# A change to a kernel

A Trainium2 kernel in raw Bass. Each change is traced through the code before it is run; then its result is given, and at the end why.

## The inputs

From the reference program:

~~~python
kernel_name = 'mk_decoder_postln_d1_seqx_r8_4365b9'
~~~

The reference program's inputs, by name, type and shape:

~~~text
x: float32 [8, 128, 128]
ctx_1024: float32 [8, 77, 128]
L0_attn_w_qkv: float32 [128, 3072]
L0_attn_w_conv: float32 [16, 1, 13, 1]
L0_attn_w_fc: float32 [1024, 128]
L0_attn_b_fc: float32 [128]
L0_ffn_gate_w: float32 [128, 8]
L0_ffn_w1: float32 [8, 128, 512]
L0_ffn_b1: float32 [8, 512]
L0_ffn_w2: float32 [8, 512, 128]
L0_ffn_b2: float32 [8, 128]
~~~

## The kernel

This version passes the check below. Parts that the changes do not touch are left out, as marked.

~~~python
from contextlib import ExitStack
import concourse.bass as bass
from concourse import mybir
F32 = mybir.dt.float32
U32 = mybir.dt.uint32
ALU = mybir.AluOpType
ACT = mybir.ActivationFunctionType
AX_X = mybir.AxisListType.X
P = 128
B, N, D = 8, 128, 128
H, DH = 16, 64
M = 32
L = N // M
ITERS = 6
K = 13
S = 77
E, F = 8, 512
FK = F // P
PAIRS = H // 2
HG = H // 4
# ... lines 21 to 26 stand in the diff
QKL_BANKS = (6, 7, 0, 1, 4, 5, 6, 7)
WT_BANKS = (4, 5, 0, 1, 6, 7)
GG_VECTOR = (5, 7, 9, 11, 13, 15)
U_VECTOR = (0, 2)
U_SCALAR = (1, 3, 4, 5, 6, 7)
GG_SCALAR = tuple(h for h in range(H) if h not in GG_VECTOR)
ROW = D + 2
# ... lines 34 to 37 left out
HB = B // 2
DE = D + E
# ... lines 40 to 47 left out
ROOT, QB, QA = cubic_factors()
def program(nc, x, ctx_in, w_qkv, w_conv, w_fc, b_fc, gate_w, w1, b1, w2, b2, out):
    ctx = ExitStack()
    with ctx:
        def sb(name, shape, dtype=F32):
            return ctx.enter_context(nc.sbuf_tensor(name, shape, dtype))
        def sem(name):
            return ctx.enter_context(nc.semaphore(name))
        banks = ctx.enter_context(nc.psum_tensor("banks", [P, 8, BANK], F32))
        bank = [banks[:, i, :] for i in range(8)]
        ident = sb("ident", [P, P])
        eye_a = sb("eye_a", [P, M])
        ones = sb("ones", [1, P])
        x_sb = sb("x_sb", [P, B, D])
        xT = sb("xT", [P, B * N])
        wqkv = sb("wqkv", [P, 3 * H * DH])
        WT = sb("WT", [P, 3, PAIRS, D])
        wfc = sb("wfc", [P, PAIRS, D])
        NV = sb("NV", [P, H, D])
        qkl = sb("qkl", [P, PAIRS, 2, B * M])
        GG = sb("GG", [P, B, 2, H, M])
        A1 = sb("A1", [P, B, H, M])
        E3 = sb("E3", [P, B, HG, N])
        E3T = sb("E3T", [P, 2, BANK])
        YT = sb("YT", [P, 2, BANK])
        A2 = sb("A2", [P, GROUPS, M])
        A2T = sb("A2T", [P, GROUPS, M])
        V = sb("V", [P, GROUPS, 2, M])
        MM = sb("MM", [P, GROUPS, 2, M])
        GB = sb("GB", [P, GROUPS, M])
# ... lines 78 to 83 stand in the diff
        xb = sb("xb", [P, B, D])
        gw = sb("gw", [P, E])
        b1T = sb("b1T", [P, E * FK])
        st = sb("st", [P, 1440])
        prio = sb("prio", [P, E])
        before = sb("before", [P, P])
# ... lines 90 to 94 left out
        slot_u = sb("slot_u", [P, B], U32)
        expert_u = sb("expert_u", [1, NB], U32)
        number_u = sb("number_u", [P, NB], U32)
        xl = E3T[:, 1, 0:B * M]
        b1n = YT[0:E * FK, 0, 0:P]
# ... lines 100 to 108 stand in the diff
        gx = v_flat[0:S, 0:1024].rearrange("p (b n) -> p b n", b=B)
        w2s = E3[:].rearrange("p b g n -> p (b g n)").rearrange("p (e k d) -> p e k d", e=E, k=FK)
        y = wqkv[:, 0:1024].rearrange("p (b d) -> p b d", b=B)
        x1 = wqkv[:, 1024:2048].rearrange("p (b d) -> p b d", b=B)
        xTn = wqkv[:, 2048:3072]
        ctxn = ctxe[:, :, 0:D]
        gwc = res[:, D:DE]
        x2e = MM[:].rearrange("p g w m -> p (g w m)")[:, 0:B * ROW].rearrange("p (b c) -> p b c", b=B)
        x2 = x2e[:, :, 0:D]
        slot_no = E3T[:].rearrange("p s c -> p (s c)")[:, 0:NS * P]
        chosen = [A1[:].rearrange("p b h m -> p (b h m)")[:, BANK * n:BANK * n + NS * P] for n in range(2, 8)]
# ... lines 120 to 124 left out
        w1b = gg_flat[:, 0:W1_SLOTS * F].rearrange("p (s f) -> p s f", s=W1_SLOTS)
        hT = gg_flat[:, 2048:2048 + 3 * F].rearrange("p (s c) -> p s c", s=3)
        yt = gg_flat[:, 4096:4096 + 4 * D].rearrange("p (s d) -> p s d", s=4)
        b2b = gg_flat[:, 5120:5120 + B2_SLOTS * D].rearrange("p (s d) -> p s d", s=B2_SLOTS)
        Q = WT[:].rearrange("p w a d -> p (w a d)")[:, 0:GROUPS * M].rearrange("p (g m) -> p g m", g=GROUPS)
# ... lines 130 to 135 left out
        ve, ac = sem("vector_step"), sem("scalar_step")
# ... lines 137 to 145 left out
        P0_mm, W0_ready = sem("P0_mm"), sem("W0_ready")
        ctxT_mm, ctxT_ready, b1T_ready = sem("ctxT_mm"), sem("ctxT_ready"), sem("b1T_ready")
        NV_mm, NV_ready = sem("NV_mm"), sem("NV_ready")
        sim1_mm, sim1_shift, exp1_done, rsum1, A1_ready = (sem("sim1_mm"), sem("sim1_shift"), sem("exp1_done"),
                                                           sem("rsum1"), sem("A1_ready"))
        sim3_mm, max3_ready, exp3_done, rsum3, attn3_ready = (sem("sim3_mm"), sem("max3_ready"), sem("exp3_done"),
# ... lines 152 to 160 stand in the diff
                                                     sem("xa_mm"))
        x2_ready, res_ready, gsum_ready, gwc_ready = sem("x2_ready"), sem("res_ready"), sem("gsum_ready"), sem("gwc_ready")
        ctxg_mm, ctxe_ready, nmr_ready = sem("ctxg_mm"), sem("ctxe_ready"), sem("nmr_ready")
        gate_scaled, gate_exp, weight_ready = sem("gate_scaled"), sem("gate_exp"), sem("weight_ready")
        counting_ready, slot_no_ready, chosen_ready, sorted_mm = (sem("counting_ready"), sem("slot_no_ready"),
# ... lines 166 to 180 left out
        padded = nc.dram_tensor("padded_taps", (H, 2 * P - 1), F32)
        xs_dram = nc.dram_tensor("sorted_tokens", (NB * P, ROW), F32)
        toeplitz = bass.AP(padded, 0, [[1, P], [2 * P - 1, H], [1, N]])
        cols = {}
        at = 0
        for name, n in (("mx2", GROUPS), ("rs2", GROUPS), ("cs", GROUPS), ("rows", GROUPS), ("peak", 2), ("pk", 2),
                        ("prod", 1), ("cinv", 1), ("c", 1), ("mx1", B * H), ("rs1", B * H), ("nm3", B * HG),
                        ("s3", B * HG), ("r3", B * HG), ("bn", 6 * NB), ("mv", 2 * NB), ("sd", NB), ("rstd", NB),
# ... lines 189 to 193 left out
                        ("slots", HB * E), ("slot", B), ("bexp", NB)):
            cols[name] = (at, n)
            at += n
        assert at <= 1440
        def stat(name, lo=0, n=None):
# ... lines 199 to 204 stand in the diff
            return list(values)
        def xa(n):
            return banks[:, XA_BANK[n]:XA_BANK[n] + 2, 0:2 * DE].rearrange("p k (b c) -> p k b c", b=2)
        def xa_of(b):
# ... lines 209 to 215 left out
        def quad(q):
            return slice(M * q, M * (q + 1))
        block = ctx.enter_context(nc.Block())
        @block.sync
        def _(sp):
# ... lines 221 to 227 left out
            sp.dma_start(bfc, b_fc.rearrange("(a d) -> a d", a=1).broadcast_to([P, D])).then_inc(in_bfc, 16)
# ... lines 229 to 232 left out
            sp.dma_start(Tt[:], toeplitz).then_inc(in_T, 16)
# ... lines 234 to 242 left out
            def second_bias(j):
                if j >= B2_SLOTS:
                    sp.wait_ge(down_read, j - B2_SLOTS + 1)
                sp.dma_start(b2b[:, j % B2_SLOTS, :], b2.rearrange("(a e) d -> a e d", a=1).broadcast_to([P, E, D])[:, experts[j], :]
# ... lines 247 to 259 left out
            for n, (lo, hi) in enumerate(LOADS):
                sp.dma_start(xs[:, lo:hi, :], slot_rows(xs_dram)[:, lo:hi, :]).then_inc(xs_loaded[n], 16)
# ... lines 262 to 269 left out
        def _(pool):
# ... lines 271 to 275 left out
            nc.gpsimd.memset(ident[:], 0.0).then_inc(zero_done, 1)
            pool.wait_ge(zero_done, 1)
            nc.gpsimd.affine_select(out=ident[:], in_=ident[:], compare_op=ALU.not_equal, fill=1.0, base=0,
# ... lines 279 to 297 left out
            first = P - 1 - K // 2
            nc.gpsimd.tensor_copy(tapr[:, first:first + K], taps[:, ::-1]).then_inc(taps_rev, 1)
            pool.wait_ge(taps_rev, 1)
            nc.gpsimd.tensor_scalar(tapr[:, P - 1:P], tapr[:, P - 1:P], 1.0, None, ALU.add).then_inc(taps_ready, 1)
            pool.wait_ge(ident_ready, 1)
            for q in range(4):
                eye = ident[quad(q), quad(q)]
                nc.gpsimd.tensor_scalar(eye_a[quad(q), :], eye, QA, None, ALU.mult).then_inc(const_ready, 1)
            pool.wait_ge(const_ready, 1 + E + 4)
            nc.gpsimd.tensor_copy(res[:, 0:D], ident[:]).then_inc(res_ready, 1)
# ... lines 308 to 311 left out
            nc.gpsimd.tensor_tensor(xb[:], x_sb[:], bfc.unsqueeze(1).broadcast_to([P, B, D]), ALU.add
                                    ).then_inc(xb_ready, 1)
            pool.wait_ge(c_ready, 1)
            for n in range(2):
                nc.gpsimd.tensor_scalar(V[:, 16 * n:16 * n + 16, 1, :], A2[:, 16 * n:16 * n + 16], stat("c"), None,
                                        ALU.mult).then_inc(W0_ready, 1)
            for b in range(B):
# ... lines 319 to 326 stand in the diff
            pool.wait_ge(counting_ready, 1)
            for n in range(NS):
                nc.gpsimd.tensor_scalar(slot_no[:, P * n:P * n + P], counting[:], float(P * n), None, ALU.add
                                        ).then_inc(slot_no_ready, 1)
            pool.wait_ge(pos_ready, 1)
            for b in range(B):
                nc.gpsimd.tensor_scalar(x2e[:, b, D + 1:ROW], stat("pos"), float(N * b) - NO_ROW, None, ALU.add
                                        ).then_inc(number_ready, 1)
            pool.wait_ge(minus_half, 1)
            def deviation(n):
                lo = HB * (n % 2)
                pool.wait_ge(var_ready, n + 1)
                nc.gpsimd.tensor_tensor(stat("rstd", lo, HB), stat("sd", lo, HB), stat("mhalf").broadcast_to([P, HB]),
                                        ALU.pow).then_inc(std_ready, 1)
            def sort_rows(n, lo, hi):
                pool.wait_ge(x2_ready, hi)
                pool.wait_ge(weight_ready, n + 1)
                pool.wait_ge(slot_ready, n + 1)
                for b in range(lo, hi):
# ... lines 346 to 361 left out
            for j in range(NB):
                if j + 1 < NB:
                    slot_deviation(j + 1)
                pool.wait_ge(number_ready, B + 1 + sum(j >= lo for lo, _ in LOADS))
                pool.wait_ge(ys_ready, j + 1)
                nc.gpsimd.indirect_dma_start(out=out.rearrange("b n d -> (b n) d"),
                                             out_offset=bass.IndirectOffsetOnAxis(number_u[:, j:j + 1], 0),
                                             in_=ys[:, j, :], in_offset=None, bounds_check=B * N - 1,
                                             oob_is_err=False).then_inc(rows_sent, 16)
        @block.tensor
        def _(pe):
            mm, tr = nc.tensor.matmul, nc.tensor.transpose
            pe.wait_ge(ident_ready, 1)
            pe.wait_ge(in_x, 16)
            for b in range(B):
                i = tr(bank[b // 4][:, P * (b % 4):P * (b % 4 + 1)], x_sb[:, b, :], ident[:])
# ... lines 378 to 412 left out
            for p in range(PAIRS):
# ... lines 414 to 420 left out
            sim2(HG - 1)
# ... lines 422 to 425 left out
            for h in range(H):
# ... lines 427 to 432 left out
                k = slice(DH * (h % 2), DH * (h % 2) + DH)
                mm(bank[(4 + h) % 8][:, 0:256], WT[k, 0, h // 2, :], qkl[k, h // 2, 1, :], start=True, stop=True)
                mm(bank[(4 + h) % 8][:, 256:512], WT[k, 1, h // 2, :], qkl[k, h // 2, 0, :],
                   start=True, stop=True).then_inc(GG_mm, 1)
            def peaks():
                pe.wait_ge(peak_ready, 1)
                for w in range(2):
                    i = tr(bank[3][0:1, P * w:P * w + P], stat("peak", w, 1), ident[:])
                i.then_inc(peak_mm, 1)
            def scale():
                pe.wait_ge(const_ready, 1)
                pe.wait_ge(cinv_ready, 1)
                mm(bank[3][:, 256:257], ones[:], stat("cinv")[0:1, :], start=True, stop=True).then_inc(c_mm, 1)
            def head_values(n, first, second):
                for p in range(4 * n, 4 * n + 4):
                    for w in range(2):
                        k = slice(DH * w, DH * w + DH)
                        c = P * (p % 4)
                        i = mm(bank[second if w else first][:, c:c + P], WT[k, 2, p, :], wfc[k, p, :],
                               start=True, stop=True)
                i.then_inc(NV_mm, 1)
            def first_contexts():
                for b in range(4):
                    i = tr(bank[0][:, S * b:S * b + S], ctxn[:, b, :], ident[0:S, 0:S])
                i.then_inc(ctxT_mm, 1)
            def small_transposes():
                for b in range(4, B):
                    tr(bank[7][:, S * (b % 4):S * (b % 4) + S], ctxn[:, b, :], ident[0:S, 0:S])
                tr(bank[7][:, 4 * S:4 * S + E * FK], b1n, ident[0:E * FK, 0:E * FK])
                pe.wait_ge(route_const, 3 + 8 + NB + E)
                pe.wait_ge(in_gate, 16)
                mm(bank[7][:, BANK - P - E:BANK - P], ones_pp[:], gw[:], start=True, stop=True)
                mm(bank[7][:, BANK - P:BANK], ones_pp[:], before[:], start=True, stop=True).then_inc(ctxT_mm, 1)
            def squares(n):
                for g in range(16 * n, 16 * n + 16):
                    for q in range(4):
# ... lines 469 to 474 stand in the diff
            head_values(0, 4, 7)
            pe.wait_ge(in_ctx, 16)
            pe.wait_ge(*GG_stored(12))
            first_contexts()
# ... lines 479 to 481 left out
            for s in range(B + 5):
                if s < B:
                    if s >= 2:
                        pe.wait_ge(sim1_shift, s - 1)
                    mm(bank[1 + s % 2][:], xTr[:, s, :], GG[:, s, 0].rearrange("p h m -> p (h m)"),
# ... lines 487 to 489 left out
                    if s >= 2:
                        pe.wait_ge(exp3_done, HG * (s - 1))
                    for g in range(HG):
                        i = mm(bank[5 + s % 2][:, N * g:N * g + N], GG[:, s, 1, 4 * g:4 * g + 4].rearrange("p h m -> p (h m)"),
                               xT[:, N * s:N * s + N], start=True, stop=True)
# ... lines 495 to 511 left out
                if 3 <= s < B + 3:
# ... lines 513 to 516 left out
                    for g in range(HG):
                        i = tr(bank[7][:, P * g:P * g + P], E3[:, b, g, :], ident[:])
                    i.then_inc(E3T_mm, 1)
                if 4 <= s < B + 4:
# ... lines 521 to 524 left out
                    mm(bank[0][:], x_sb[:, b, :], E3T[:, b % 2, :], start=True, stop=True).then_inc(YT_mm, 1)
                if s >= 5:
                    b = s - 5
                    pe.wait_ge(YT_ready, b + 1)
                    if b < 2:
                        pe.wait_ge(V_ready, 2 * (b + 1))
                    if b >= 2:
                        pe.wait_ge(R_ready, b - 1)
                    for h in range(H):
# ... lines 534 to 618 stand in the diff
                pe.wait_ge(*U_stored(b))
                for g in range(HG):
                    i = mm(bank[4 + b // 4][:, D * (b % 4):D * (b % 4) + D], CT[:, b, g, :], U[:, b, g, :],
                           start=(g == 0), stop=(g == HG - 1))
                if b % 4 == 3:
# ... lines 624 to 633 stand in the diff
                values(b)
            attention_output(4)
            attention_output(5)
            def transposed(src, ready, n, done):
                for b in halves[n]:
                    pe.wait_ge(ready, b + 1)
                    i = tr(bank[n][:, N * (b % 4):N * (b % 4) + N], src[:, b, :], ident[:])
                i.then_inc(done, 1)
            def context_scores(n):
                pe.wait_ge(x1T_ready, n + 1)
                for b in halves[n]:
                    i = mm(bank[2 + n][0:S, N * (b % 4):N * (b % 4) + N], ctxT[:, b, :], xTn[:, N * b:N * b + N],
                           start=True, stop=True)
                i.then_inc(cs_mm, 1)
            def context_gates():
                pe.wait_ge(ctxT_ready, 2)
                pe.wait_ge(gwc_ready, 1)
                for b in range(B):
                    i = mm(bank[0][0:S, E * b:E * b + E], ctxT[:, b, :], gwc, start=True, stop=True)
                i.then_inc(ctxg_mm, 1)
            def residual(n):
                pe.wait_ge(res_ready, 2)
                for b in halves[n]:
                    at, w = DE * (b % 2), DE * (2 - b % 2)
                    mm(bank[XA_BANK[n] + b % HB // 2][:, at:at + w], xTn[:, N * b:N * b + N], res[:, 0:w],
                       start=(b % 2 == 0), stop=False)
            def context_values(n):
                pe.wait_ge(gx_ready, n + 1)
                pe.wait_ge(ctxe_ready, 1)
                for b in halves[n]:
                    i = mm(xa_of(b), gx[:, b, :], ctxe[:, b, :], start=False, stop=(b % 2 == 1))
                i.then_inc(xa_mm, 1)
            width = (1 + HB) * E
            def earlier_half():
                for b in range(HB):
                    mm(bank[1][:, 0:width], ones_pp[:],
                       stat("gm0", (HB + b) * E, E).unsqueeze(1).broadcast_to([P, 1 + HB, E]), start=(b == 0), stop=False)
                pe.wait_ge(carry_ready, 1)
                mm(bank[1][:, 0:width], ones[:], stat("carry")[0:1, :], start=False, stop=False)
            def ranks(n):
                pe.wait_ge(sel_ready, n + 1)
                mm(bank[n][:, 0:width], before[:], stat(f"gm{n}", HB * E, width), start=(n == 0), stop=False)
                for k in range(1, 1 + HB):
                    i = mm(bank[n][:, 0:width], ones_pp[:], stat(f"gm{n}", (HB - k) * E, width),
                           start=False, stop=(k == HB))
                i.then_inc(rank_mm, 1)
            def sorted_cleared():
                pe.wait_ge(xs_zero, 1)
                pe.wait_ge(number_ready, B)
                for n in range(2):
                    mm(bank[2 + n][:, 0:2 * ROW], ones[:], xs[0:1, 0:2, :], start=True, stop=False)
# ... lines 685 to 716 left out
            def tokens_transposed(j):
                if j < NS:
                    pe.wait_ge(rows_stored[j // 2], 1)
                else:
                    pe.wait_ge(xs_loaded[sum(j >= lo for lo, _ in LOADS[1:])], 16)
                    pe.wait_ge(xsT_ready, j - 1)
                tr(bank[T_BANKS[j] if j < NS else 6 + j % 2][:, 0:P], xs[:, j, 0:D], ident[:]).then_inc(xsT_mm, 1)
# ... lines 724 to 756 left out
        def _(act):
            for i in range(2):
                act.wait_ge(xl_ready, i + 1)
                nc.scalar.copy(xT[:, BANK * i:BANK * (i + 1)], bank[i][:]).then_inc(xT_ready, 1)
# ... lines 761 to 766 left out
            for p in range(1, PAIRS, 2):
                act.wait_ge(qkl_mm, p + 1)
                nc.scalar.copy(qkl[:, p], bank[QKL_BANKS[p]][:].rearrange("p (w c) -> p w c", w=2)).then_inc(qkl_odd, 1)
# ... lines 770 to 776 left out
            for h in GG_SCALAR:
                act.wait_ge(GG_mm, h + 1)
                nc.scalar.copy(GG[:, :, :, h, :].rearrange("p b w m -> p w b m"),
                bank[(4 + h) % 8][:].rearrange("p (w b m) -> p w b m", w=2, b=B)).then_inc(GG_scalar, 1)
            def head_values(n, first, second):
                act.wait_ge(NV_mm, n + 1)
                nc.scalar.copy(NV[:, 8 * n:8 * n + 8:2, :], bank[first][:].rearrange("p (a d) -> p a d", a=4)
                               ).then_inc(ac, 1)
                nc.scalar.copy(NV[:, 8 * n + 1:8 * n + 8:2, :], bank[second][:].rearrange("p (a d) -> p a d", a=4)
                               ).then_inc(NV_ready, 1)
            def contexts(n):
                act.wait_ge(ctxT_mm, n + 1)
                nc.scalar.copy(ctxT[:, 4 * n:4 * n + 4, :],
                               bank[7 * n][:, 0:4 * S].rearrange("p (a s) -> p a s", a=4)).then_inc(ctxT_ready, 1)
            def small_transposes():
                contexts(1)
                nc.scalar.copy(counting[:], bank[7][:, BANK - P:BANK]).then_inc(counting_ready, 1)
                nc.scalar.mul(gwc, bank[7][:, BANK - P - E:BANK - P], -1.0 / D).then_inc(gsum_ready, 1)
                nc.scalar.copy(b1T[:], bank[7][:, 4 * S:4 * S + E * FK]).then_inc(b1T_ready, 1)
            def first_P(n):
                act.wait_ge(P0_mm, n + 1)
                act.wait_ge(c_ready, 1)
                nc.scalar.activation(V[:, 16 * n:16 * n + 16, 0, :],
                                     bank[3 + n][:].rearrange("p (g m) -> p g m", g=16),
                                     ACT.Copy, scale=stat("c")).then_inc(V_ready, 2)
            head_values(0, 4, 7)
            contexts(0)
            for s in range(B + 5):
                if 4 <= s < B + 4:
                    act.wait_ge(YT_mm, s - 3)
                    nc.scalar.copy(YT[:, (s - 4) % 2, :], bank[0][:]).then_inc(YT_ready, 1)
                if s < B:
                    act.wait_ge(sim1_shift, s + 1)
                    nc.scalar.activation(A1[:, s], A1[:, s], ACT.Exp, scale=DH ** -0.5 / L).then_inc(exp1_done, 1)
                    act.wait_ge(max3_ready, s + 1)
                    for g in range(HG):
                        nc.scalar.activation(E3[:, s, g, :], bank[5 + s % 2][:, N * g:N * g + N], ACT.Exp,
                                             bias=stat("nm3", HG * s + g, 1), scale=DH ** -0.5 / L,
                                             accum_out=stat("s3", HG * s + g, 1)).then_inc(exp3_done, 1)
# ... lines 816 to 820 left out
                if s == 3:
                    first_P(1)
                if s >= 5:
                    b = s - 5
# ... lines 825 to 846 stand in the diff
            def transposed(n, done, ready):
                act.wait_ge(done, n + 1)
                nc.scalar.copy(xTn[:, BANK * n:BANK * n + BANK], bank[n][:]).then_inc(ready, 1)
            def context_gelu(n):
# ... lines 851 to 858 left out
            def second_norm(n):
                for b in range(HB * n, HB * n + HB):
                    nc.scalar.activation(x2[:, b, :], xa_of(b)[:, 0:D], ACT.Identity, bias=stat("nmr", b, 1),
# ... lines 862 to 869 left out
            nc.scalar.copy(ctxe[:, :, D:DE], bank[0][0:S, 0:B * E].rearrange("p (b e) -> p b e", b=B)
# ... lines 871 to 883 left out
            def tokens_transposed(j):
                act.wait_ge(xsT_mm, j + 1)
                nc.scalar.copy(xsT[:, j, :], bank[T_BANKS[j] if j < NS else 6 + j % 2][:, 0:P]).then_inc(xsT_ready, 1)
            act.wait_ge(xs_cleared, 16)
            act.wait_ge(sorted_mm, 1)
            nc.scalar.copy(xs[:, 0:2, :], bank[2][:, 0:2 * ROW].rearrange("p (j c) -> p j c", j=2)).then_inc(rows_stored[0], 1)
# ... lines 890 to 907 left out
        def _(dve):
            v = nc.vector
            count = [0]
            def step(ins):
                ins.then_inc(ve, 1)
                count[0] += 1
            def settle():
                dve.wait_ge(ve, count[0])
# ... lines 916 to 922 left out
            for i in range(2):
                g = slice(16 * i, 16 * i + 16)
                ps = bank[2 + i][:].rearrange("p (g m) -> p g m", g=16)
# ... lines 926 to 928 left out
                v.tensor_tensor(A2[:, g], ps, stat("mx2", 16 * i, 16).unsqueeze(2).broadcast_to([P, 16, M]),
                                ALU.subtract).then_inc(sim2_shift, 1)
            for i in range(2):
# ... lines 932 to 937 left out
                v.tensor_tensor(A2[:, g], A2[:, g], stat("rs2", 16 * i, 16).unsqueeze(2).broadcast_to([P, 16, M]),
                                ALU.mult).then_inc(A2_ready, 1)
# ... lines 940 to 947 left out
            v.transpose(A2T[:].rearrange("p g m -> p (g m)"), A2[:].rearrange("p g m -> p (g m)")).then_inc(A2T_ready, 1)
            for h in (9, 11, 13, 15):
                GG_copy(h)
            step(v.tensor_reduce(stat("cs"), A2[:], AX_X, ALU.add))
            dve.wait_ge(A2T_ready, 1)
            step(v.tensor_reduce(stat("rows"), A2T[:], AX_X, ALU.add))
# ... lines 954 to 960 left out
            step(v.tensor_tensor(stat("prod")[0:1, :], stat("pk", 0, 1)[0:1, :], stat("pk", 1, 1)[0:1, :], ALU.mult))
            settle()
            v.reciprocal(stat("cinv")[0:1, :], stat("prod")[0:1, :]).then_inc(cinv_ready, 1)
            for s in range(B + 3):
                if s == 1:
                    dve.wait_ge(gsum_ready, 1)
                    dve.wait_ge(in_gate, 16)
                    v.tensor_tensor(gwc, gwc, gw[:], ALU.add).then_inc(gwc_ready, 1)
                if s < B:
                    ps = bank[1 + s % 2][:].rearrange("p (h m) -> p h m", h=H)
                    dve.wait_ge(sim1_mm, s + 1)
                    step(v.tensor_reduce(stat("mx1", H * s, H), ps, AX_X, ALU.max))
                    dve.wait_ge(sim3_mm, s + 1)
                    step(v.tensor_reduce(stat("nm3", HG * s, HG),
                                         bank[5 + s % 2][:].rearrange("p (g n) -> p g n", g=HG), AX_X, ALU.max))
                    settle()
                    v.tensor_tensor(A1[:, s], ps, stat("mx1", H * s, H).unsqueeze(2).broadcast_to([P, H, M]),
                                    ALU.subtract).then_inc(sim1_shift, 1)
                    v.tensor_scalar(stat("nm3", HG * s, HG), stat("nm3", HG * s, HG), -DH ** -0.5 / L, None,
                                    ALU.mult).then_inc(max3_ready, 1)
# ... lines 981 to 989 left out
                if 1 <= s < B + 1:
                    b = s - 1
                    dve.wait_ge(exp3_done, HG * (b + 1))
                    v.reciprocal(stat("r3", HG * b, HG), stat("s3", HG * b, HG)).then_inc(rsum3, 1)
                    dve.wait_ge(exp1_done, b + 1)
                    step(v.tensor_reduce(stat("rs1", H * b, H), A1[:, b], AX_X, ALU.add))
                    settle()
                    v.reciprocal(stat("rs1", H * b, H), stat("rs1", H * b, H)).then_inc(rsum1, 1)
            dve.wait_ge(route_const, 3 + 8 + NB + 1)
            step(v.tensor_reduce(stat("pos"), before[:], AX_X, ALU.add))
            settle()
# ... lines 1001 to 1034 stand in the diff
            def variance(n, rows):
                lo = HB * (n % 2)
                for b in range(lo, lo + HB):
                    step(v.bn_stats(stat("bn", 6 * b, 6), rows(b)))
                settle()
                for b in range(lo, lo + HB):
                    step(v.bn_aggr(stat("mv", 2 * b, 2), stat("bn", 6 * b, 6)))
                settle()
                v.tensor_scalar(stat("sd", lo, HB), mean_var(lo)[:, :, 1], EPS, None, ALU.add).then_inc(var_ready, 1)
            def mean_var(lo):
                return stat("mv", 2 * lo, 2 * HB).rearrange("p (b w) -> p b w", w=2)
            def first_norm(n):
                lo = HB * n
                dve.wait_ge(attn_mm, n + 1)
                step(v.tensor_tensor(y[:, lo:lo + HB, :], xb[:, lo:lo + HB, :],
                                     bank[4 + n][:].rearrange("p (b d) -> p b d", b=HB), ALU.add))
# ... lines 1051 to 1053 left out
                for b in range(lo, lo + HB):
                    v.tensor_scalar(x1[:, b, :], y[:, b, :], stat("mv", 2 * b, 1), stat("rstd", b, 1),
                                    ALU.subtract, ALU.mult).then_inc(x1_ready, 1)
# ... lines 1057 to 1061 left out
            def select(n):
                z = xa(n)[:, :, :, D:DE]
# ... lines 1064 to 1067 left out
                step(v.tensor_tensor(half("gp", n, E).rearrange("p (k b e) -> p k b e", k=2, b=2), z,
                                     half("gmx", n).rearrange("p (k b) -> p k b", k=2).unsqueeze(3).broadcast_to(pairs),
                                     ALU.subtract))
                gm = grid(stat(f"gm{n}", HB * E, HB * E))
                settle()
                step(v.scalar_tensor_tensor(out=gm, in0=grid(half("gp", n, E)), scalar=0.0,
                                            in1=prio[:].unsqueeze(1).broadcast_to(he), op0=ALU.is_ge, op1=ALU.mult))
# ... lines 1075 to 1077 left out
                v.tensor_tensor(gm, gm, half("gsm", n).unsqueeze(2).broadcast_to(he), ALU.is_equal
                                ).then_inc(sel_ready, 1)
            def second_variance(n):
                variance(2 + n, lambda b: xa_of(b)[:, 0:D])
            def shift_and_scale(n):
                dve.wait_ge(std_ready, 3 + n)
                v.tensor_tensor(grid(half("gs", n, E)), grid(half("gp", n, E)),
                                half("rstd", n).unsqueeze(2).broadcast_to(he), ALU.mult).then_inc(gate_scaled, 1)
                v.scalar_tensor_tensor(out=half("nmr", n), in0=mean_var(HB * n)[:, :, 0], scalar=-1.0,
                                       in1=half("rstd", n), op0=ALU.mult, op1=ALU.mult).then_inc(nmr_ready, 1)
            def token_weights(n):
# ... lines 1089 to 1091 left out
                v.reciprocal(x2e[:, HB * n:HB * n + HB, D], half("grs", n)).then_inc(weight_ready, 1)
# ... lines 1093 to 1111 left out
            def first_slots():
# ... lines 1113 to 1119 left out
                v.tensor_scalar(grid(stat("carry", 0, HB * E))[0:1], stat("start")[0:1, :].unsqueeze(1).broadcast_to([1, HB, E]),
                                float(P), None, ALU.mult).then_inc(carry_ready, 1)
# ... lines 1122 to 1154 left out
            def other_experts():
                n = NB - EARLY
                held = stat("mx1", 0, n * 2 * E)[0:1, :].rearrange("p (j e) -> p j e", j=n)
                first, second = stat("cum", 0, E)[0:1, :], stat("cum", E, E)[0:1, :]
# ... lines 1159 to 1202 left out
            def numbers_taken(lo, hi):
                v.tensor_scalar(number_u[:, lo:hi], xs[:, lo:hi, D + 1], NO_ROW, None, ALU.add).then_inc(number_ready, 1)
            def normed(j):
                dve.wait_ge(slot_rstd, j + 1)
                v.tensor_scalar(ys[:, j, :], yt[:, j % 4, :], stat("mv", 2 * j, 1), stat("rstd", j, 1),
                                ALU.subtract, ALU.mult).then_inc(ys_ready, 1)
# ... lines 1209 to 1214 left out
            for j in range(NB):
# ... lines 1216 to 1231 left out
                v.tensor_scalar(stat("sd", j, 1), stat("mv", 2 * j + 1, 1), EPS, None, ALU.add).then_inc(slot_var, 1)
# ... lines 1233 to 1249 left out
~~~

## The check

Each version is built for the chip and then run in the instruction-level simulator with its race detector on. The run must end, and the outputs must be finite and agree with the reference within bounds. A version can fail by a data race, a semaphore race, a deadlock, NaN or inf, wrong values, a read of memory that it has not written, or a refusal by the build. The simulator fills memory that was never written with NaN and refuses most reads of bytes that still belong to an earlier tile.

## Change 1, to the kernel above

~~~diff
--- before.py
+++ after.py
@@ -21,6 +21,11 @@
 GROUPS = B * HG
 CH = 4
 GC = GROUPS // CH
+RING = 3
+PV_BANKS = (1, 2, 5)
+QM_BANKS = (6, 7, 0)
+CT_BANK = 3
+CT_PARTS = ((0, 5), (5, 10), (10, 16))
 NB = B * N // P + E - 1
 EPS = 1e-5
 BANK = 512
@@ -78,6 +83,7 @@
         Tt = sb("Tt", [P, H, N])
         taps = sb("taps", [H, K])
         tapr = sb("tapr", [H, 2 * P - 1])
+        A1n = sb("A1n", [P, H, M])
         ctxe = sb("ctxe", [S, B, DE])
         res = sb("res", [P, 2 * DE])
         ctxT = sb("ctxT", [P, B, S])
@@ -100,9 +106,9 @@
         bfc = YT[:, 1, 0:D]
         gg_flat = GG[:].rearrange("p b w h m -> p (b w h m)")
         b1T3 = b1T[:].rearrange("p (e k) -> p e k", e=E)
-        CC = gg_flat[:, 0:4096].rearrange("p (b h m) -> p b h m", b=B, h=H)
         U = gg_flat[:, 4096:8192].rearrange("p (b g d) -> p b g d", b=B, g=HG)
         CT = A1[:].rearrange("p b h m -> p (b h m)").rearrange("p (b g n) -> p b g n", b=B, g=HG)
+        W = A2T
         xTr = GB[:].rearrange("p g m -> p (g m)").rearrange("p (b n) -> p b n", b=B)
         R = E3
         v_flat = V[:].rearrange("p g w m -> p (g w m)")
@@ -152,9 +158,9 @@
                                                               sem("rsum3"), sem("attn3_ready"))
         E3T_mm, E3T_ready, YT_mm, YT_ready = sem("E3T_mm"), sem("E3T_ready"), sem("YT_mm"), sem("YT_ready")
         R_mm, R_ready = sem("R_mm"), sem("R_ready")
-        C_mm, C_even, C_odd = sem("C_mm"), sem("C_even"), sem("C_odd")
-        CT_mm, CT_even, CT_odd = sem("CT_mm"), sem("CT_even"), sem("CT_odd")
-        PV_mm, MQ_ready, QM_mm, V_ready = sem("PV_mm"), sem("MQ_ready"), sem("QM_mm"), sem("V_ready")
+        CT_mm, CT_free = sem("CT_mm"), sem("CT_free")
+        PV_mm, MM_ready, Q_ready, QM_mm, V_ready = (sem("PV_mm"), sem("MM_ready"), sem("Q_ready"), sem("QM_mm"),
+                                                    sem("V_ready"))
         U_mm, U_vector, U_scalar = sem("U_mm"), sem("U_vector"), sem("U_scalar")
         attn_mm, var_ready, std_ready, x1_ready = sem("attn_mm"), sem("var_ready"), sem("std_ready"), sem("x1_ready")
         x1T_mm, x1T_ready, cs_mm, gx_ready, xa_mm = (sem("x1T_mm"), sem("x1T_ready"), sem("cs_mm"), sem("gx_ready"),
@@ -199,6 +205,8 @@
             a, k = cols[name]
             return st[:, a + lo:a + lo + (k if n is None else n)]
         steps = ITERS * CH
+        def ring(k):
+            return slice(GC * (k % RING), GC * (k % RING) + GC)
         def expert_numbers(engine, lo, hi):
             _, values = nc.values_load_multi_w_load_instructions(expert_u[0:1, lo:hi], engines=[engine], min_val=0,
                                                                  max_val=E - 1)
@@ -319,8 +327,11 @@
                 pool.wait_ge(rsum3, b + 1)
                 nc.gpsimd.tensor_tensor(E3[:, b], E3[:, b], stat("r3", HG * b, HG).unsqueeze(2)
                                         .broadcast_to([P, HG, N]), ALU.mult).then_inc(attn3_ready, 1)
+            for b in range(B):
                 pool.wait_ge(rsum1, b + 1)
-                nc.gpsimd.tensor_tensor(A1[:, b], A1[:, b], stat("rs1", H * b, H).unsqueeze(2)
+                if b >= 1:
+                    pool.wait_ge(CT_mm, b)
+                nc.gpsimd.tensor_tensor(A1n[:], A1[:, b], stat("rs1", H * b, H).unsqueeze(2)
                                         .broadcast_to([P, H, M]), ALU.mult).then_inc(A1_ready, 1)
             pool.wait_ge(QM_mm, steps)
             nc.gpsimd.memset(xs, 0.0).then_inc(xs_zero, 1)
@@ -469,6 +480,33 @@
                         t = A2T[quad(q), g, :]
                         i = mm(bank[3 + n][quad(q), M * (g % 16):M * (g % 16) + M], t, t, start=True, stop=True)
                 i.then_inc(P0_mm, 1)
+            def first_of(k, n, q):
+                g = GC * (k % RING) + n
+                return mm(bank[PV_BANKS[k % RING]][quad(q), 64 * n:64 * n + 64], V[quad(q), g, 0, :], V[quad(q), g],
+                          start=True, stop=True)
+            def second_of(k, n, q):
+                g = GC * (k % RING) + n
+                return mm(bank[QM_BANKS[k % RING]][quad((q + 2) % 4), 64 * n:64 * n + 64], Q[quad(q), g, :],
+                          MM[quad(q), g], start=True, stop=True)
+            def first_product(k):
+                for n in range(GC):
+                    for q in range(4):
+                        i = first_of(k, n, q)
+                i.then_inc(PV_mm, 1)
+            def both_products(k):
+                for n in range(GC):
+                    for q in range(4):
+                        i = first_of(k + 2, n, q)
+                    for q in range(4):
+                        j = second_of(k, n, q)
+                i.then_inc(PV_mm, 1)
+                j.then_inc(QM_mm, 1)
+            def convolution(lo, hi):
+                for h in range(lo, hi):
+                    i = mm(bank[CT_BANK][quad(h % 4), N * (h // 4):N * (h // 4) + N], A1n[:, h, :], Tt[:, h, :],
+                           start=True, stop=True)
+                if hi == H:
+                    i.then_inc(CT_mm, 1)
             pe.wait_ge(in_wfc, 16)
             pe.wait_ge(*GG_stored(8))
             pe.wait_ge(*GG_stored(11))
@@ -534,85 +572,38 @@
                         i = mm(bank[3 + b % 2][quad(h % 4), P * (h // 4):P * (h // 4) + P],
                                YT[:, b % 2, M * h:M * h + M], NV[:, h, :], start=True, stop=True)
                     i.then_inc(R_mm, 1)
-            def convolution(first):
-                for p in range(first, first + 4):
-                    if p >= 4:
-                        pe.wait_ge(C_even if p % 2 == 0 else C_odd, (p - 4) // 2 + 1)
-                    for w in range(2):
-                        i = mm(bank[4 + p % 4][:, 256 * w:256 * w + 256], Tt[:, 2 * p + w, :], A1[:, :, 2 * p + w, :],
-                               start=True, stop=True)
-                    i.then_inc(C_mm, 1)
+                if s == B + 1:
+                    pe.wait_ge(sim1_shift, B)
+                    pe.wait_ge(V_ready, 2)
+                    pe.wait_ge(W0_ready, 1)
+                    first_product(0)
+                    first_product(1)
             pe.wait_ge(W0_ready, 2)
             pe.wait_ge(YT_ready, B)
-            pe.wait_ge(sim1_shift, B)
             pe.wait_ge(exp3_done, HG * B)
-            pe.wait_ge(R_ready, B - 1)
             pe.wait_ge(in_T, 16)
-            pe.wait_ge(A1_ready, B)
-            def first_of(c, n, q):
-                g = GC * c + n
-                return mm(bank[c % 2][quad(q), 64 * n:64 * n + 64], V[quad(q), g, 0, :], V[quad(q), g],
-                          start=True, stop=True)
-            def second_of(c, n, q, last):
-                g, w = GC * c + n, M * last
-                return mm(bank[2 + c % 2][quad((q + 2) % 4), 64 * n + w:64 * n + 64], Q[quad(q), g, :],
-                          MM[quad(q), g, 1 if last else 0:2, :], start=True, stop=True)
-            def first_product(c):
-                for n in range(GC):
-                    for q in range(4):
-                        i = first_of(c, n, q)
-                i.then_inc(PV_mm, 1)
-            def second_product(c):
-                for n in range(GC):
-                    for q in range(4):
-                        i = second_of(c, n, q, True)
-                i.then_inc(QM_mm, 1)
-            def both_products(c, d, last):
-                for n in range(GC):
-                    for q in range(4):
-                        i = first_of(c, n, q)
-                    for q in range(4):
-                        j = second_of(d, n, q, last)
-                i.then_inc(PV_mm, 1)
-                j.then_inc(QM_mm, 1)
-            first_product(0)
-            first_product(1)
-            with pe.Fori(1, ITERS) as r:
-                for n in range(CH):
-                    pe.wait_ge(V_ready, CH * r + (n - 1))
-                    pe.wait_ge(MQ_ready, 2).then_inc(MQ_ready, -2)
-                    both_products((n + 2) % CH, n, False)
-            for n in range(CH):
-                k = steps - CH + n
-                pe.wait_ge(MQ_ready, 2).then_inc(MQ_ready, -2)
-                if n < 2:
-                    pe.wait_ge(V_ready, k + 3)
-                    both_products(n + 2, n, True)
-                else:
-                    if n == 2:
-                        pe.wait_ge(R_ready, B)
-                    convolution(4 * (n - 2))
-                    pe.wait_ge(V_ready, k + 3)
-                    second_product(n)
-            pe.wait_ge(C_even, 4)
-            pe.wait_ge(C_odd, 4)
-            for b in range(B):
-                if b >= 4:
-                    pe.wait_ge(CT_even if b % 2 == 0 else CT_odd, (b - 4) // 2 + 1)
-                for g in range(HG):
-                    i = tr(bank[4 + b % 4][:, N * g:N * g + N], CC[:, b, 4 * g:4 * g + 4].rearrange("p h m -> p (h m)"),
-                           ident[:])
-                i.then_inc(CT_mm, 1)
+            pe.wait_ge(R_ready, B - 1).then_inc(CT_free, 1)
+            with pe.Fori(1, steps // RING + 1) as r:
+                for i in range(RING):
+                    pe.wait_ge(V_ready, RING * r + i)
+                    pe.wait_ge(Q_ready, 1).then_inc(Q_ready, -1)
+                    both_products(i)
+                    if i == 0:
+                        pe.wait_ge(CT_free, 1).then_inc(CT_free, -1)
+                        pe.wait_ge(A1_ready, 1).then_inc(A1_ready, -1)
+                    convolution(*CT_PARTS[i])
             def U_stored(b):
                 if b in U_VECTOR:
                     return U_vector, U_VECTOR.index(b) + 1
                 return U_scalar, U_SCALAR.index(b) + 1
             def values(b):
+                if b == CT_BANK:
+                    pe.wait_ge(CT_free, 1)
                 if b >= 4:
                     pe.wait_ge(*U_stored(b - 4))
                 for g in range(HG):
                     for q in range(4):
-                        i = mm(bank[b % 4][quad(q), D * g:D * g + D], V[quad(q), HG * b + g, 1, :],
+                        i = mm(bank[b % 4][quad(q), D * g:D * g + D], W[quad(q), HG * b + g, :],
                                R[quad(q), b, g, :], start=True, stop=True)
                 i.then_inc(U_mm, 1)
             def attention_output(b):
@@ -624,10 +615,9 @@
                     i.then_inc(attn_mm, 1)
             halves = (range(0, B // 2), range(B // 2, B))
             pe.wait_ge(V_ready, steps + CH)
+            pe.wait_ge(R_ready, B)
             for b in halves[0]:
                 values(b)
-            pe.wait_ge(CT_even, 4)
-            pe.wait_ge(CT_odd, 4)
             for b in halves[0]:
                 attention_output(b)
             for b in halves[1]:
@@ -825,22 +815,18 @@
                     act.wait_ge(R_mm, b + 1)
                     nc.scalar.copy(R[:, b], bank[3 + b % 2][:].rearrange("p (g d) -> p g d", g=HG)).then_inc(R_ready, 1)
             for k in range(steps):
-                c, last = k % CH, k >= steps - CH
-                if k >= steps - 2:
-                    for p in (1, 3) if k == steps - 2 else (5, 7):
-                        act.wait_ge(C_mm, p + 1)
-                        nc.scalar.copy(CC[:, :, 2 * p:2 * p + 2].rearrange("p b h m -> p h b m"),
-                                       bank[4 + p % 4][:].rearrange("p (h b m) -> p h b m", h=2, b=B)
-                                       ).then_inc(C_odd, 1)
                 act.wait_ge(QM_mm, k + 1)
-                ps = bank[2 + c % 2][:].rearrange("p (g w m) -> p g w m", g=GC, w=2)
-                if last:
-                    nc.scalar.mul(V[:, GC * c:GC * c + GC, 1, :], ps[:, :, 1, :], 0.25).then_inc(V_ready, 1)
+                ps = bank[QM_BANKS[k % RING]][:].rearrange("p (g w m) -> p g w m", g=GC, w=2)
+                if k >= steps - CH:
+                    c = k % CH
+                    nc.scalar.mul(W[:, GC * c:GC * c + GC, :], ps[:, :, 1, :], 0.25).then_inc(V_ready, 1)
                 else:
-                    nc.scalar.mul(V[:, GC * c:GC * c + GC], ps, 0.25).then_inc(V_ready, 1)
-            for b in range(1, B, 2):
-                act.wait_ge(CT_mm, b + 1)
-                nc.scalar.copy(CT[:, b], bank[4 + b % 4][:].rearrange("p (g n) -> p g n", g=HG)).then_inc(CT_odd, 1)
+                    act.wait_ge(MM_ready, k + 2)
+                    nc.scalar.mul(V[:, ring(k + CH)], ps, 0.25).then_inc(V_ready, 1)
+                if k % RING == RING - 1:
+                    b = k // RING
+                    act.wait_ge(CT_mm, b + 1)
+                    nc.scalar.copy(CT[:, b], bank[CT_BANK][:].rearrange("p (g n) -> p g n", g=HG)).then_inc(CT_free, 1)
             def values(b):
                 act.wait_ge(U_mm, b + 1)
                 nc.scalar.copy(U[:, b], bank[b % 4][:].rearrange("p (g d) -> p g d", g=HG)).then_inc(U_scalar, 1)
@@ -1001,34 +987,31 @@
             v.tensor_scalar(stat("pos"), stat("pos"), -1.0, float(N - 1), ALU.mult, ALU.add).then_inc(pos_ready, 1)
             dve.wait_ge(const_ready, 1 + E + 4)
             for k in range(steps):
-                c, last = k % CH, k >= steps - CH
-                g = slice(GC * c, GC * c + GC)
+                g = ring(k)
                 if k >= CH:
                     dve.wait_ge(V_ready, k + 1)
                 else:
-                    dve.wait_ge(V_ready, 2 * (c // 2 + 1))
-                    dve.wait_ge(W0_ready, c // 2 + 1)
+                    dve.wait_ge(V_ready, 2 * (k // 2 + 1))
+                    dve.wait_ge(W0_ready, k // 2 + 1)
                 step(v.scalar_tensor_tensor(out=GB[:, g], in0=V[:, g, 0, :], scalar=QB,
                                             in1=eye_a[:].unsqueeze(1).broadcast_to([P, GC, M]),
                                             op0=ALU.mult, op1=ALU.add))
                 dve.wait_ge(PV_mm, k + 1)
-                ps = bank[c % 2][:].rearrange("p (g w m) -> p g w m", g=GC, w=2)
-                if last:
-                    v.scalar_tensor_tensor(out=MM[:, g, 1, :], in0=V[:, g, 1, :], scalar=ROOT, in1=ps[:, :, 1, :],
-                                           op0=ALU.mult, op1=ALU.subtract).then_inc(MQ_ready, 1)
-                else:
-                    v.scalar_tensor_tensor(out=MM[:, g].rearrange("p g w m -> p (g w m)"),
-                                           in0=V[:, g].rearrange("p g w m -> p (g w m)"), scalar=ROOT,
-                                           in1=bank[c % 2][:], op0=ALU.mult, op1=ALU.subtract).then_inc(MQ_ready, 1)
-                settle()
-                v.tensor_tensor(Q[:, g, :], GB[:, g], ps[:, :, 0, :], ALU.add).then_inc(MQ_ready, 1)
-            for p in range(0, PAIRS, 2):
-                dve.wait_ge(C_mm, p + 1)
-                v.tensor_copy(CC[:, :, 2 * p:2 * p + 2].rearrange("p b h m -> p h b m"),
-                              bank[4 + p % 4][:].rearrange("p (h b m) -> p h b m", h=2, b=B)).then_inc(C_even, 1)
-            for b in range(0, B, 2):
-                dve.wait_ge(CT_mm, b + 1)
-                v.tensor_copy(CT[:, b], bank[4 + b % 4][:].rearrange("p (g n) -> p g n", g=HG)).then_inc(CT_even, 1)
+                if k >= RING:
+                    dve.wait_ge(QM_mm, k - RING + 1)
+                pv = bank[PV_BANKS[k % RING]]
+                v.scalar_tensor_tensor(out=MM[:, g].rearrange("p g w m -> p (g w m)"),
+                                       in0=V[:, g].rearrange("p g w m -> p (g w m)"), scalar=ROOT,
+                                       in1=pv[:], op0=ALU.mult, op1=ALU.subtract).then_inc(MM_ready, 1)
+                if k == 0:
+                    settle()
+                    dve.wait_ge(MM_ready, 1)
+                    dve.wait_ge(V_ready, CH)
+                    dve.wait_ge(W0_ready, 2)
+                    step(v.tensor_copy(V[:, ring(RING)], V[:, GC * RING:GC * RING + GC]))
+                settle()
+                v.tensor_tensor(Q[:, g, :], GB[:, g], pv[:].rearrange("p (g w m) -> p g w m", g=GC, w=2)[:, :, 0, :],
+                                ALU.add).then_inc(Q_ready, 1)
             for b in U_VECTOR:
                 dve.wait_ge(U_mm, b + 1)
                 v.tensor_copy(U[:, b], bank[b % 4][:].rearrange("p (g d) -> p g d", g=HG)).then_inc(U_vector, 1)
~~~

### Trace

1. Hunks in order.
 - Constants: RING=3, PV banks (1,2,5), QM banks (6,7,0), CT bank 3, and the head split (0,5),(5,10),(10,16).
 - New SBUF `A1n` [P,16,32], 2 KiB per partition. `CC` goes and `W = A2T` comes.
 - C_*, CT_even, CT_odd and MQ_ready go. CT_free, MM_ready and Q_ready come.
 - `ring(k)` is a slice of 8 groups.
 - Pool: one loop becomes two, and A1 is normalised into A1n.
 - PE: first products at s == B+1, a loop of 8 trips of 3 steps, convolution straight to CT layout, values reading W, and an R_ready wait.
 - ACT: ring writes, W for the last four steps, CT copies.
 - DVE: ring slots, the chunk 3 copy, split semaphores.

2. Numbers: GROUPS=32, GC=8, steps=24. Step k uses slot k%3. ACT step k makes V(k+4) in slot (k+1)%3. Slot 0 first holds V(0), so where does V(3) go? At k=0 DVE does `tensor_copy(V[:, ring(RING)], V[:, GC * RING:...])`, groups 24..31 into slot 0. V(0)'s readers are finished by then: first_product(0) through PV_mm>=1, GB(0) through settle, MM(0) through MM_ready>=1. Q(0) reads only GB and PSUM. The source is complete through V_ready>=4 and W0_ready>=2.

3. PE reads V(3) in both_products(1). V_ready>=4 alone would not cover the DVE copy. Q(0) runs after a settle that includes the copy, and PE consumed Q_ready for step 0 before that read. Covered.

4. ACT step 0 overwrites slot 1 (V(1)). It waits MM_ready>=2; MM(1) follows GB(1) in DVE's strict FIFO and follows PV_mm>=2. ACT step 2 overwrites slot 0 (V(3)) after MM_ready>=4. Step 19 writes V(23) after MM_ready>=21. Each displaced chunk is V(k+1), read by MM number k+2, so the count matches.

5. PE trips: step k=3(r-1)+i waits V_ready>=3r+i=k+3. The initial total is 4, and ACT step j brings it to j+5, so V(k+2), from ACT step k-2, gives k+3. k=2 needs 5 (ACT step 0); k=12 needs 15 (step 10); k=23 needs 26 (step 21). ACT step 21 needs QM_mm 22, already issued. No cycle.

6. Steps 22 and 23 also issue first_of(24) and first_of(25). These index slots 0 and 1 and write banks 1 and 2. ACT writes W in place of V from k=20, so V is stable. Bank 1 was last read by Q(21) and bank 2 by Q(22), both consumed before these writes. The extra results are never read.

7. PSUM reuse inside the ring. first_of(k+2) takes the bank of step k-1, and Q(k-1) was consumed. second_of(k) takes the bank ACT read at step k-3, and V_ready>=k+3 covers ACT step k-2. DVE rewrites MM and Q slots from k=3 after `QM_mm, k - RING + 1`: k=3 needs 1, k=23 needs 21. GB(3) overwrites what Q(0) read, both on DVE, with the settles of steps 1 and 2 between them.

8. Entry to the ring. At s=9, banks 1 and 2 were last used by sim1 for s=7 and before; sim1_shift>=8 frees them. Bank 5 and 6 scores end by exp3_done>=32, and bank 0 ends by YT_ready>=8. Bank 7 held E3T transposes; their evacuation precedes the YT product, whose wait lines are left out. Q lies over WT; all NV products precede R in PE order, and matmuls complete in order. GB lies over xTr, and DVE has waited sim1_mm up to 8.

9. Are the consumed semaphores sound? Q_ready has only DVE increments and only PE decrements. It may reach 2 after the two early products, yet the first unit always comes from Q(0). A1_ready: Pool's increment b comes after CT_mm>=b, hence after the previous decrement. CT_free: PE adds 1 after R_ready>=7, then takes it; ACT's first add follows CT_mm 1, so the adders are ordered. Total 9 adds, 8 takes; one is left for values(3), which does not take it.

10. Convolution. `A1n[:, h, :]` as [128,32] stationary against `Tt[:, h, :]` gives 32×128 at partitions 32(h%4), columns 128(h//4). The old path transposed (h%4,m) groups into the same layout, so CT agrees. The 16 outputs fill one 512-column bank. Each is a lone start/stop group with full K, so cleared bits harm nothing.

11. Bank 3: R used it for even b, and R_ready>=7 covers b=6. R(7) is in bank 4, first reused by attention_output after `pe.wait_ge(R_ready, B)`. ACT copies CT[b] over A1[:,b], 512 columns each. CT_mm b+1 implies A1_ready for b, so Pool has finished reading that row. Pool rewrites A1n for b+1 only after CT_mm b+1.

12. Circular wait test. ACT at k=2 waits CT_mm 1 after publishing V(6). PE sends CT_mm after both_products(2), which needs ACT step 0 only. PE step 3 then needs CT_free from that ACT copy and A1_ready from Pool, released by CT_mm 1. At k=23 the eighth copy has its CT_mm and its QM. Nothing closes on itself.

13. W: A2T was read by squares and by the `rows` reduction. ACT writes c=0..3 at k=20..23 with plane 1 times 0.25, the plane values used before. V_ready>=28 gates values. Bank 0 (QM of 23) is read before that value is reached. CT for attention comes through values(3)'s CT_free wait.

14. Removed waits: A1_ready B, C_*, CT_even/odd. CC vanished, so only CT and U remain. Pool `wait_ge(QM_mm, steps)` then clears `xs`. Previously the final QM_mm followed the convolution on PE; now convolution(10,16) comes after it. If xs shared Tt this would race; its definition is in left-out lines, so it cannot be judged. Loader waits on gg_flat are left out too.

15. Operands: Pool touches SBUF only. DVE's MM has one PSUM input; the ACT scale is legal. The named tensors reach about 190 KiB of 208, so 2 KiB is unlikely to overflow, though some allocations are left out.

16. Weighing: no printed line yields a fault. The riskiest new access is the copy of V(3) into live slot 0. It is closed by its PV_mm and MM_ready waits and by the settle before Q_ready. The unseen home of xs after the weakened QM_mm order is the remaining doubt. The forecast is a pass.

Verdict before the run: it passes the check (chance of passing: 73 in 100).

### Result

The version passed the check. It also gave the right result on a Trainium2 chip.

## Why change 1 passed

A near version failed with a data race:

~~~text
RaceCondition: Single-core race (core 0)
WRITE(V) without proper synchronization with prior op READ(V) which is DVE instruction #99, but this WRITE is only synchronized with DVE instructions through #97.
Prior Instruction I-3824 : DVE TensorScalarPtr wait:S[W0_ready]>=1 out=[dt.float32@GB_set:[[1024, 128], [1, 256]]] in=[dt.float32@V_set:[[2048, 128], [64, 8], [1, 32]], -2.869604565232722, dt.float32@eye_a_set:[[32, 128], [0, 8], [1, 32]]] op0=AluOpType.mult reverse0=False op1=AluOpType.add reverse1=False apply_transpose=False is_tensor_scalar_addr=False is_scalar_tensor_tensor=True is_tensor_tensor_scan=False negate_second_output=False  update:S[vector_step]++1
[cut]
~~~

From that version to this one:

~~~diff
--- before.py
+++ after.py
@@ -1005,4 +1005,6 @@
                                        in1=pv[:], op0=ALU.mult, op1=ALU.subtract).then_inc(MM_ready, 1)
                 if k == 0:
+                    settle()
+                    dve.wait_ge(MM_ready, 1)
                     dve.wait_ge(V_ready, CH)
                     dve.wait_ge(W0_ready, 2)
~~~

The likeliest break was `step(v.tensor_copy(V[:, ring(RING)], V[:, GC * RING:GC * RING + GC]))` at k == 0. It puts chunk 3 (groups 24 to 31) over slot 0 (groups 0 to 7), which still holds V(0).

V(0) has three readers: PE's `first_product(0)`, the DVE instruction writing `GB`, and the DVE instruction writing `MM`. `dve.wait_ge(PV_mm, k + 1)` covers PE. `settle()` covers the `GB` read, whose increment is on `vector_step`. `dve.wait_ge(MM_ready, 1)` covers the `MM` read.

The near version lacked the last two lines. Its message names I-3824, DVE #99: it reads V, writes `GB`, waits `W0_ready>=1` and increments `vector_step`. The write was synchronised only through #97. The writer's own record is cut off; the copy is the likely writer. The `MM` read is not named, and neither line was run without the other.

The deciding rule follows from the message, with the copy as the writer: queue order on DVE alone, with no wait, does not count as an order between a read and a later overwrite. The skill's VectorE page measures same-engine read-after-write as unsafe without a semaphore, but states no write-after-read case. The near version's effect on a chip was not run.

Afterwards, the later `settle()` before `Q` includes the copy, so `Q_ready` certifies it before PE reads V(3).

The trace in hindsight. The forecast was right. Step 2 decided it: it listed V(0)'s readers and closed the two DVE ones with "GB(0) through settle, MM(0) through MM_ready>=1", exactly the lines the near version lacked. Step 3 correctly tied the copy to PE's read of chunk 3.

The recounts hold: V_ready reaches 28, CT_free gets 9 adds and 8 takes, and the printed tensors sum to about 190 KiB.

Steps 8, 14 and 15 leaned on left-out lines: the bank 7 evacuation, the home of `xs`, the loader waits and the other allocations. The simulator found no race there in this version and the build found space; the chip run gave the right result, which does not prove every ordering on the chip.

To carry over. When a DVE copy reuses a slot that earlier DVE instructions read, list each reader and find, before the copy, a wait on an increment by that reader or by a later compute instruction of the same queue, or an explicit drain. Here `vector_step` covers the `GB` read and `MM_ready` covers the `MM` read. The passing version also relies on the second form: ACT's write over V(1) waits for `MM_ready`, which stands for the earlier `GB` read too.
